# A change to a kernel

A Trainium2 kernel in raw Bass. Each change is traced through the code before it is run; then its result is given, and at the end why.

## The inputs

The reference program's inputs, by name, type and shape:

~~~text
x: float32 [12500, 32]
src: int32 [212500]
dst: int32 [212500]
edge_attr_10: float32 [212500, 10]
edge_attr_3: float32 [212500, 3]
edge_weight: float32 [212500]
L0_gnn_W1: float32 [10, 16]
L0_gnn_W2: float32 [16, 896]
L1_gnn_weight: float32 [32, 32]
L2_gnn_W: float32 [64, 32]
L2_gnn_b: float32 [32]
L3_gnn_W1: float32 [64, 32, 32]
L3_gnn_R1: float32 [32, 32]
L3_gnn_b1: float32 [32]
L3_gnn_g1: float32 [32]
L3_gnn_be1: float32 [32]
L3_gnn_W2: float32 [64, 32, 32]
L3_gnn_R2: float32 [32, 32]
L3_gnn_b2: float32 [32]
L3_gnn_g2: float32 [32]
L3_gnn_be2: float32 [32]
L3_gnn_W3: float32 [64, 32, 32]
L3_gnn_R3: float32 [32, 32]
L3_gnn_b3: float32 [32]
L3_gnn_g3: float32 [32]
L3_gnn_be3: float32 [32]
~~~

## The kernel

This version passes the check below. Parts that the changes do not touch are left out, as marked.

~~~python
from contextlib import ExitStack
import concourse.bass as bass
from concourse import mybir
F32 = mybir.dt.float32
I32 = mybir.dt.int32
ALU = mybir.AluOpType
ACT = mybir.ActivationFunctionType
AX_X = mybir.AxisListType.X
P = 128
J = 8
GROUP = P * J
U = 4
W = 128
C = 32
NODES = 12500
NP, NB = 125, 100
EDGES = 212500
TRIPS = -(-EDGES // (GROUP * U))
NG = TRIPS * U
EPAD = NG * GROUP
# ... lines 21 to 23 left out
AGG = NODES + 12 + W
HID, OUTS = 16, 48
FEATS = 2 * C + 16
# ... lines 27 to 31 left out
def group_rows(dram, width):
    if width == 1:
        return dram.rearrange("(g p j) -> g p j", p=P, j=J)
    return dram.rearrange("(g p j) w -> g p (j w)", p=P, j=J)
class Maker:
    def __init__(self, nc, ctx):
        self.nc, self.ctx = nc, ctx
    def sb(self, name, shape, dt=F32):
        return self.ctx.enter_context(self.nc.sbuf_tensor(name, shape, dt))
    def ps(self, name, shape):
        return self.ctx.enter_context(self.nc.psum_tensor(name, shape, F32))
    def sem(self, name):
        return self.nc.alloc_semaphore(name=name)
class Chain:
    def __init__(self, eng, sem):
        self.eng, self.sem, self.n = eng, sem, 0
    def do(self, ins):
        self.n += 1
        ins.then_inc(self.sem, 1)
        self.eng.wait_ge(self.sem, self.n)
def bc(ap, shape, axis):
    return ap.unsqueeze(axis).broadcast_to(shape)
def stage_windows(nc, ctx, dst, dstrel_d, base_d, passes_d, iota_c, ident):
# ... lines 55 to 65 left out
    loaded, made, stored, spanned, zeroed, kept = (m.sem(n) for n in (
        "win_loaded", "win_made", "win_stored", "win_spanned", "win_zeroed", "win_kept"))
    ready = m.sem("win_ready")
    with nc.Block() as block:
# ... lines 70 to 91 left out
        def _(dve):
            chain = Chain(dve, made)
            rel = dstf[:, :].rearrange("s (g e) -> s g e", g=2)
# ... lines 95 to 107 left out
def stage_edge_geometry(nc, ctx, attr3, unit_d, basis_d):
# ... lines 109 to 120 left out
    loaded, vec_done, act_done, consts = (m.sem(n) for n in ("geo_loaded", "geo_vec", "geo_act", "geo_consts"))
# ... lines 122 to 126 left out
    with nc.Block() as block:
# ... lines 128 to 156 left out
        def _(dve):
            chain = Chain(dve, vec_done)
            for c in range(CH):
# ... lines 160 to 163 left out
                dve.tensor_reduce(norm2[:, :], sq[:, :, :], AX_X, ALU.add).then_inc(squared, 1)
# ... lines 165 to 176 left out
                dve.sem_inc(basis_ready, 1)
def stage_layernorm(nc, ctx, tag, x, h, table):
# ... lines 179 to 185 left out
    with nc.Block() as block:
        @block.vector
        def _(dve):
# ... lines 189 to 194 left out
            dve.tensor_scalar(var[:, :], var[:, :], 1.0 / C, LN_EPS, ALU.mult, ALU.add).then_inc(varied, 1)
# ... lines 196 to 204 left out
        def _(sp):
# ... lines 206 to 208 left out
            if table.shape[0] > NODES:
                sp.dma_start(table[DUMP:DUMP + 1, :], h[0:1, 0, :]).then_inc(stored, 16)
            sp.wait_ge(stored, 16 + 16 * (table.shape[0] > NODES))
def set_up_scatter(dve, chain, agg, rows, nodes_row, iota_c, base_sb, base_loaded):
    chain.do(dve.memset(base_sb[:, 0:1], 0))
    chain.do(dve.memset(agg[0:rows, :], 0.0))
    chain.do(dve.tensor_copy(nodes_row[:, :], iota_c[:, :]))
    dve.wait_ge(base_loaded, 32)
def window_of(dve, agg, rows, base_sb, index):
    start = dve.value_load(base_sb[0:1, bass.ds(index, 1)], min_val=0, max_val=DUMP)
    return agg[0:rows, bass.ds(start, W)]
# ... lines 220 to 226 stand in the diff
def load_windows(sp, base_sb, passes_sb, base_d, passes_d, base_loaded):
    sp.dma_start(base_sb[0:1, 1:NG + 1], base_d.rearrange("(a s) -> a s", a=1)).then_inc(base_loaded, 16)
# ... lines 229 to 242 stand in the diff
    passes_sb = m_.sb("passes_sb" + tag, [1, 1], I32)
    partial = m_.ps("partial" + tag, [P, 512])
    loaded = [m_.sem(f"loaded{b}" + tag) for b in range(U)]
# ... lines 246 to 254 stand in the diff
            load_windows(sp, base_sb, passes_sb, base_d, passes_d, base_loaded)
            with sp.Fori(0, number_of_passes(sp, passes_sb, base_loaded)) as p:
                with sp.Fori(0, TRIPS) as it:
                    for b in range(U):
                        sp.wait_ge(added, (p * TRIPS + it) * U + b + 1)
                        sp.dma_start(idx[b][:, :], src_v[bass.ds(it * U + b, 1)].rearrange("a p j -> (a p) j"))\
# ... lines 261 to 275 stand in the diff
                                out=got[b][:, j, 0:C], out_offset=None, in_=table[:, :],
                                in_offset=bass.IndirectOffsetOnAxis(ap=idx[b][:, j:j + 1], axis=0))\
                                .then_inc(gathered[b], 16)
# ... lines 279 to 301 stand in the diff
                        dve.tensor_tensor(window, window, partial[0:rows, 0:W], ALU.add).then_inc(added, 1)
# ... lines 303 to 319 stand in the diff
    m_ = Maker(nc, ctx)
    K12 = 16
    idx = [m_.sb(f"idx{b}" + tag, [P, J], I32) for b in range(U)]
    rel = [m_.sb(f"rel{b}" + tag, [P, J]) for b in range(U)]
    bas = [m_.sb(f"bas{b}" + tag, [P, J, 20]) for b in range(U)]
    got = [m_.sb(f"got{b}" + tag, [P, J, C]) for b in range(U)]
    xk = [m_.sb(f"xk{b}" + tag, [P, J, 4, C]) for b in range(2)]
    xkT = [m_.sb(f"xkT{b}" + tag, [P, J, P]) for b in range(2)]
    prod = [m_.sb(f"prod{b}" + tag, [P, K12, C]) for b in range(PROD)]
# ... lines 329 to 334 stand in the diff
    turned = [m_.ps(f"turned{h}" + tag, [P, 512]) for h in range(2)]
    ys = [m_.ps(f"ys{r}" + tag, [P, 512]) for r in range(YR3)]
# ... lines 337 to 345 stand in the diff
    with nc.Block() as block:
        @block.sync
        def _(sp):
            load_windows(sp, base_sb, passes_sb, base_d, passes_d, base_loaded)
            sp.dma_start(wt[:, :, :], weight.rearrange("(k q) c o -> (q c) k o", q=4)).then_inc(weight_loaded, 16)
            def load(b, g):
                sp.dma_start(idx[b][:, :], src_v[g].rearrange("a p j -> (a p) j")).then_inc(loaded[b], 16)
                sp.dma_start(rel[b][:, :], rel_v[g].rearrange("a p j -> (a p) j")).then_inc(loaded[b], 16)
                sp.dma_start(bas[b][:, :, :].rearrange("p j w -> p (j w)"),
                             bas_v[g].rearrange("a p j -> (a p) j")).then_inc(loaded[b], 16)
            passes = number_of_passes(sp, passes_sb, base_loaded)
            with sp.Fori(0, passes) as p:
# ... lines 358 to 365 stand in the diff
            def gather(b, uses):
                pool.wait_ge(loaded[b], uses * (16 * LOADS))
                pool.sem_inc(started, 1)
                for j in range(J):
                    pool.indirect_dma_start(
                        out=got[b][:, j, :], out_offset=None, in_=table[:, :],
                        in_offset=bass.IndirectOffsetOnAxis(ap=idx[b][:, j:j + 1], axis=0))\
                        .then_inc(gathered[b], 16)
            passes = number_of_passes(pool, passes_sb, base_loaded)
            with pool.Fori(0, passes) as p:
                with pool.Fori(0, TRIPS) as it:
                    for b in range(U):
                        gather(b, p * TRIPS + it + 1)
            gather(0, passes * TRIPS + 1)
# ... lines 380 to 396 stand in the diff
            def scale_features(uses, b):
                dve.wait_ge(loaded[b], uses * (16 * LOADS))
                dve.wait_ge(gathered[b], uses * (16 * J))
# ... lines 400 to 408 stand in the diff
            with dve.Fori(0, passes) as p:
                dve.memset(msg[1][:, :, :], 0.0)
                dve.memset(onehot[1][:, :, :], 0.0).then_inc(cleared, 1)
                with dve.Fori(0, TRIPS) as it:
                    for b in range(U):
                        k = dve.snap(p * TRIPS + it + 1)
                        m = (k - 1) * U + b + 1
# ... lines 416 to 423 stand in the diff
                                dve.tensor_tensor(prod[j % PROD][:, :, :],
                                                  ys[j % YR3][:, :].rearrange("p (k o) -> p k o", o=C),
                                                  bc(bas[b][:, j, 4:20], [P, K12, C], 2), ALU.mult)\
                                   .then_inc(y_free, 1)
                            if j >= 1:
                                dve.wait_ge(y_free, t + j + YR3)
                                ins = dve.tensor_reduce(msg[b % 2][:, j - 1, :],
# ... lines 431 to 467 stand in the diff
                        m = pe.snap((p * TRIPS + it) * U + b + 1)
                        t = pe.snap((m - 1) * J)
                        for j in range(J):
                            if j % 4 == 0:
                                pe.wait_ge(turned_kept, m * 2 - 1 + j // 4)
                            pe.wait_ge(y_free, t + j + 1)
# ... lines 474 to 486 stand in the diff
    CV = 24
    HH = HID // 2
    idx = [m_.sb(f"p_idx{b}", [P, J], I32) for b in range(U)]
    idt = [m_.sb(f"p_idt{b}", [P, J], I32) for b in range(U)]
    rel = [m_.sb(f"p_rel{b}", [P, J]) for b in range(U)]
# ... lines 492 to 494 left out
    got = [m_.sb(f"p_got{b}", [P, J, FEATS]) for b in range(U)]
# ... lines 496 to 504 left out
    vo = m_.sb("p_vo", [P, J, 8, 3])
    msg = [m_.sb(f"p_msg{b}", [P, J, C]) for b in range(2)]
    onehot = [m_.sb(f"p_onehot{b}", [P, J, W]) for b in range(2)]
    wt = m_.sb("p_wt", [FEATS, HID, OUTS])
    w2s = m_.sb("p_w2s", [HID, 7, P])
# ... lines 510 to 515 stand in the diff
    turned = [m_.ps(f"p_turned{h}", [P, 512]) for h in range(2)]
    small = m_.ps("p_small", [P, 512])
    ys = [m_.ps(f"p_ys{r}", [P, 2, 512]) for r in range(YR0)]
# ... lines 519 to 528 stand in the diff
    wt_d = nc.dram_tensor("wt_laid_d", (FEATS, HID, OUTS), F32).ap()
    views = [group_rows(src, 1), group_rows(dst, 1), group_rows(dstrel_d, 1), group_rows(edge_weight, 1),
             group_rows(unit_d, 3), group_rows(attr10, 10)]
    LOADS = len(views)
    (A_S, B_S, A_G, B_G, WC, WD, WE), SC_C, SC_E, SC_V = range(7), 7, 8, 9
# ... lines 534 to 536 left out
    with nc.Block() as block:
        @block.sync
        def _(sp):
            load_windows(sp, base_sb, passes_sb, base_d, passes_d, base_loaded)
            sp.dma_start(w2s[:, :, :].rearrange("h i u -> h (i u)"), W2).then_inc(w_loaded, 16)
            for j in range(J):
                sp.wait_ge(w_zeroed, 2)
                sp.dma_start(w1b[10 * j:10 * j + 10, j, :], W1).then_inc(w1_loaded, 16)
            sp.dma_start(wt_d.rearrange("f h o -> f (h o)"), zero[:, :]).then_inc(w_laid, 16)
            sp.dma_start(w2_d[:, 0:7].rearrange("h i u w -> h (i u w)"),
                         W2).then_inc(w_laid, 16)
            sp.wait_ge(w_scaled, 3)
            sp.dma_start(w2_d[:, 7:10].rearrange("h i u w -> h (i u w)"),
                         wsc[:, :, :].rearrange("h i u -> h (i u)")).then_inc(w_laid, 16)
            sp.wait_ge(w_laid, 48)
            blocks = 0
            for half in range(2):
# ... lines 554 to 558 left out
                for row, step, part, col in parts:
                    sp.dma_start(wt_d[row:row + 7 * step + 1:step, :, col:col + 8],
                                 w2_d[:, part, u, :].rearrange("h u w -> u h w")).then_inc(w_laid, 16)
                    blocks += 1
            sp.wait_ge(w_laid, 48 + 16 * blocks)
            sp.dma_start(wt[:, :, :].rearrange("f h o -> f (h o)"), wt_d.rearrange("f h o -> f (h o)"))\
              .then_inc(wt_loaded, 16)
            def load(b, g):
                for buf, view in zip((idx[b][:, :], idt[b][:, :], rel[b][:, :], nrm[b][:, :],
                                      uni[b][:, :, :].rearrange("p j w -> p (j w)"), emb[b][:, :]), views):
                    sp.dma_start(buf, view[g].rearrange("a p j -> (a p) j")).then_inc(loaded[b], 16)
            passes = number_of_passes(sp, passes_sb, base_loaded)
            with sp.Fori(0, passes) as p:
# ... lines 572 to 579 stand in the diff
            pool.memset(zero[:, :], 0.0).then_inc(w_zeroed, 1)
            pool.memset(w1b[:, :, :], 0.0).then_inc(w_zeroed, 1)
            def gather(b, uses):
                pool.wait_ge(loaded[b], uses * (16 * LOADS))
                pool.sem_inc(started, 1)
                for j in range(J):
                    for half, ix in enumerate((idx, idt)):
                        pool.indirect_dma_start(
                            out=got[b][:, j, C * half:C * half + C], out_offset=None, in_=table[:, :],
                            in_offset=bass.IndirectOffsetOnAxis(ap=ix[b][:, j:j + 1], axis=0))\
                            .then_inc(gathered[b], 16)
            passes = number_of_passes(pool, passes_sb, base_loaded)
            with pool.Fori(0, passes) as p:
                with pool.Fori(0, TRIPS) as it:
                    for b in range(U):
                        gather(b, p * TRIPS + it + 1)
            gather(0, passes * TRIPS + 1)
# ... lines 597 to 602 stand in the diff
                    act.activation(gotT[b][:, 4 * h:4 * h + 4, :].rearrange("p j e -> p (j e)"),
                                   turned[h][0:FEATS, :], ACT.Copy).then_inc(turned_kept, 1)
                act.wait_ge(emb_turned, m)
                act.activation(embT[:, :], small[0:J * 10, 0:P], ACT.Copy).then_inc(emb_kept, 1)
                act.wait_ge(hid_ready, m)
                act.activation(hid[b][:, :, :].rearrange("p j h -> p (j h)"), small[:, P:P + J * HID], ACT.Relu,
                               scale=2.0 ** 0.5 / 10.0 ** 0.5 / 16.0 ** 0.5).then_inc(hid_kept, 1)
            act.wait_ge(w_loaded, 16)
# ... lines 611 to 621 stand in the diff
                           .then_inc(squashed, 1)
        @block.vector
        def _(dve):
            def make_feats(uses, b, m):
                dve.wait_ge(loaded[b], uses * (16 * LOADS))
                dve.wait_ge(gathered[b], uses * (32 * J))
                for half in range(2):
                    dve.tensor_tensor(nv[b % 2][:, :, half, :, :],
                                      got[b][:, :, C * half + 8:C * half + C].rearrange("p j (u i) -> p j u i", i=3),
                                      bc(uni[b][:, :, :], [P, J, 8, 3], 2), ALU.mult).then_inc(feat_parts, 1)
                dve.wait_ge(feat_parts, m * 2)
                dve.tensor_reduce(got[b][:, :, 2 * C:FEATS], nv[b % 2][:, :, :, :, :].rearrange("p j a u i -> p j (a u) i"),
                                  AX_X, ALU.add).then_inc(feats, 1)
            chain = Chain(dve, setup)
            dve.wait_ge(w_loaded, 16)
# ... lines 637 to 646 stand in the diff
                dve.memset(msg[1][:, :, :], 0.0)
                dve.memset(onehot[1][:, :, :], 0.0).then_inc(cleared, 1)
                with dve.Fori(0, TRIPS) as it:
                    for b in range(U):
                        k = dve.snap(p * TRIPS + it + 1)
                        m = dve.snap((k - 1) * U + b + 1)
# ... lines 653 to 655 left out
                        dve.tensor_scalar(nrm_g[:, :], nrm[b][:, :], TANH_GAIN, None, ALU.mult).then_inc(post, 1)
                        for j in range(J + 1):
                            if j < J:
                                if j == 0:
                                    dve.wait_ge(hid_kept, m)
                                dve.wait_ge(y_ready, t + j + 1)
                                dve.tensor_tensor(prod[j % PROD][:, :, :].rearrange("p (a h) o -> p a h o", a=2),
                                                  ys[j % YR0][:, :, 0:HH * OUTS]
                                                  .rearrange("p a (h o) -> p a h o", o=OUTS),
                                                  bc(hid[b % 2][:, j, :].rearrange("p (a h) -> p a h", a=2),
                                                     [P, 2, HH, OUTS], 3), ALU.mult).then_inc(y_free, 1)
                            if j >= 1:
                                dve.wait_ge(y_free, t + j + YR0)
# ... lines 669 to 682 stand in the diff
                        dve.wait_ge(squashed, m)
                        dve.tensor_tensor(gate[:, :, :], act_sg[b % 2][:, :, 8:16],
                                          bc(nrm_g[:, :], [P, J, 8], 2), ALU.mult).then_inc(post, 1)
                        dve.wait_ge(post, m * 4 - 2)
                        dve.tensor_tensor(vo[:, :, :, :], vo[:, :, :, :],
                                          outs[b % 2][:, :, CV:OUTS].rearrange("p j (i u) -> p j u i", i=3),
                                          ALU.add).then_inc(post, 1)
                        dve.tensor_tensor(msg[b % 2][:, :, 0:8], act_sg[b % 2][:, :, 0:8],
                                          bc(nrm_g[:, :], [P, J, 8], 2), ALU.mult)
                        dve.wait_ge(post, m * 4)
                        dve.tensor_tensor(msg[b % 2][:, :, 8:C].rearrange("p j (u i) -> p j u i", i=3),
                                          vo[:, :, :, :], bc(gate[:, :, :], [P, J, 8, 3], 3), ALU.mult)\
# ... lines 695 to 718 stand in the diff
                pe.wait_ge(emb_kept, m)
                pe.matmul(small[:, P:P + J * HID], embT[:, :], w1b[:, :, :].rearrange("r j h -> r (j h)"),
                          start=True, stop=True).then_inc(hid_ready, 1)
# ... lines 722 to 729 stand in the diff
                with pe.Fori(0, TRIPS) as it:
                    for b in range(U):
                        m = pe.snap((p * TRIPS + it) * U + b + 1)
                        t = pe.snap((m - 1) * J)
                        for j in range(J):
                            if j % 4 == 0:
                                pe.wait_ge(turned_kept, m * 2 - 1 + j // 4)
                            pe.wait_ge(y_free, t + j + 1)
                            for a in range(2):
                                ins = pe.matmul(ys[j % YR0][:, a, 0:HH * OUTS], gotT[b % 2][:, j, :],
# ... lines 740 to 754 stand in the diff
        ins = pe.matmul(out[0:NP, C * i:C * i + C], agg[0:C, b:b + NB * (NP - 1) + 1:NB], rhs,
                        start=True, stop=True)
    return ins
BLOCKS = 16
GROUPS = [(b, min(BLOCKS, NB - b)) for b in range(0, NB, BLOCKS)]
def stage_add_product(nc, ctx, tag, x, agg, weight, ident):
    m_ = Maker(nc, ctx)
    w = m_.sb("ap_w" + tag, [C, C])
    bank = [m_.ps(f"ap_bank{i}" + tag, [P, 512]) for i in range(2)]
    loaded, multiplied, added = (m_.sem(n + tag) for n in ("ap_loaded", "ap_multiplied", "ap_added"))
    with nc.Block() as block:
# ... lines 766 to 770 left out
        def _(pe):
            if weight is not None:
                pe.wait_ge(loaded, 16)
            for n, (b0, count) in enumerate(GROUPS):
                if n >= 2:
                    pe.wait_ge(added, n - 1)
# ... lines 777 to 779 left out
        def _(dve):
            for n, (b0, count) in enumerate(GROUPS):
                dve.wait_ge(multiplied, n + 1)
                xs = x[:, b0:b0 + count, :].rearrange("p b c -> p (b c)")
                dve.tensor_tensor(xs, xs, bank[n % 2][0:NP, 0:C * count], ALU.add).then_inc(added, 1)
def stage_scatter(nc, ctx, table, src, dst, edge_weight, sums_d, iota_c, ident):
    m_ = Maker(nc, ctx)
# ... lines 787 to 789 left out
    val = [m_.sb(f"sc_val{b}", [P, J]) for b in range(U)]
    got = [m_.sb(f"sc_got{b}", [P, J, C]) for b in range(U)]
    msg = [m_.sb(f"sc_msg{b}", [P, J, C]) for b in range(2)]
    srcf = [m_.sb(f"sc_srcf{b}", [P, J]) for b in range(2)]
    same = [m_.sb(f"sc_same{b}", [P, J, P]) for b in range(2)]
    before = [m_.sb(f"sc_before{b}", [P, J, P]) for b in range(2)]
# ... lines 796 to 804 left out
    loaded = [m_.sem(f"sc_loaded{b}") for b in range(U)]
    gathered = [m_.sem(f"sc_gathered{b}") for b in range(U)]
# ... lines 807 to 812 left out
    LOADS = len(views)
    STEPS = 4
    with nc.Block() as block:
# ... lines 816 to 925 left out
        def _(pe):
            with pe.Fori(0, TRIPS) as it:
                for b in range(U):
                    m = pe.snap(it * U + b + 1)
                    pe.wait_ge(floated, m)
                    for j in range(J):
                        ins = pe.matmul(srcs[j // 4][:, P * (j % 4):P * (j % 4) + P],
# ... lines 933 to 937 left out
                    for j in range(J):
                        ins = pe.matmul(totals[b % 2][:, C * j:C * j + C], same[b % 2][:, j, :],
                                        msg[b % 2][:, j, :], start=True, stop=True)
                    ins.then_inc(totalled, 1)
def stage_scattered_product(nc, ctx, sums_d, weight, x, z, part, ident):
    m_ = Maker(nc, ctx)
    Q = P // C
    diag = m_.sb("sp_diag", [P, Q, C])
    zT = [m_.sb(f"sp_zT{i}", [P, 512]) for i in range(2)]
    turned = [m_.ps(f"sp_turned{i}", [P, 512]) for i in range(2)]
    own = [m_.ps(f"sp_own{i}", [P, 512]) for i in range(2)]
    zeroed, laid, first, turned_ready, turned_kept, own_ready, added, summed = (m_.sem("sp_" + n) for n in (
        "zeroed", "laid", "first", "turned", "kept", "own", "added", "summed"))
    loaded = [m_.sem(f"sp_loaded{k}") for k in range(TABLES)]
    flat = lambda a: a[:, :, :].rearrange("p b c -> p (b c)")
    with nc.Block() as block:
# ... lines 954 to 985 left out
        def _(pe):
            pe.wait_ge(laid, 16 * Q)
            pe.wait_ge(summed, TABLES - 1)
            for n, (b0, count) in enumerate(GROUPS):
                if n >= 2:
                    pe.wait_ge(added, n - 1)
                for i in range(count // Q):
                    ins = pe.transpose(turned[n % 2][:, NP * i:NP * i + NP],
# ... lines 994 to 997 left out
                for i in range(count // Q):
                    ins = pe.matmul(own[n % 2][0:NP, P * i:P * i + P], zT[n % 2][:, NP * i:NP * i + NP],
# ... lines 1000 to 1002 left out
    m_ = Maker(nc, ctx)
    kept, loaded, made = (m_.sem(n) for n in ("cnt_kept", "cnt_loaded", "cnt_made"))
# ... lines 1005 to 1016 left out
def stage_combine(nc, ctx, tag, agg, agg_weight, rcnt, h, self_weight, bias, y, ident):
    m_ = Maker(nc, ctx)
    Q = P // C
# ... lines 1020 to 1023 left out
    bank = [m_.ps(f"co_bank{i}" + tag, [P, 512]) for i in range(2)]
    turned = [m_.ps(f"co_turned{i}" + tag, [P, 512]) for i in range(2)]
    own = [m_.ps(f"co_own{i}" + tag, [P, 512]) for i in range(2)]
    zeroed, loaded, multiplied, turned_ready, turned_kept, own_ready, combined, steps = (
        m_.sem(n + tag) for n in ("co_zeroed", "co_loaded", "co_multiplied", "co_turned", "co_kept",
                                  "co_own", "co_combined", "co_steps"))
    loads = Q + 1 + (agg_weight is not None)
    with nc.Block() as block:
# ... lines 1032 to 1050 left out
        def _(pe):
            pe.wait_ge(loaded, 16 * loads)
            for n, (b0, count) in enumerate(GROUPS):
                if n >= 2:
                    pe.wait_ge(combined, n - 1)
                for i in range(count // Q):
                    ins = pe.transpose(turned[n % 2][:, NP * i:NP * i + NP],
# ... lines 1058 to 1063 left out
                for i in range(count // Q):
                    ins = pe.matmul(own[n % 2][0:NP, P * i:P * i + P], hT[n % 2][:, NP * i:NP * i + NP],
# ... lines 1066 to 1089 left out
def stage_batchnorm(nc, ctx, tag, y, h, leaky, gain, shift, table, x, out):
    m_ = Maker(nc, ctx)
# ... lines 1092 to 1098 left out
    zeroed, loaded, partial, totalled, varied, rooted, made, ready, stored = (m_.sem(n + tag) for n in (
# ... lines 1100 to 1103 left out
    with nc.Block() as block:
# ... lines 1105 to 1128 left out
        def _(dve):
# ... lines 1130 to 1140 left out
            dve.tensor_reduce(part[:, 1, :], sq[:, :, :].rearrange("p b c -> p c b"), AX_X, ALU.add)\
               .then_inc(partial, 1)
            dve.wait_ge(totalled, 2)
            dve.tensor_scalar(stat[:, 1, :], totals[0:NP, 1, 0:C], LN_EPS, None, ALU.add).then_inc(varied, 1)
# ... lines 1145 to 1149 left out
            last = dve.tensor_tensor(h[:, :, :], h[:, :, :], bc(srow[0:NP, :], full, 1), ALU.add)
            if table is None:
                chain.do(last)
                last = dve.tensor_tensor(flat(h), flat(h), flat(x), ALU.add)
            last.then_inc(ready, 1)
def stage_load(nc, ctx, x_in, x):
    loaded = Maker(nc, ctx).sem("x_loaded")
# ... lines 1157 to 1162 left out
def gnn_kernel(nc, x_in, src, dst, attr10, attr3, edge_weight, W1, W2, L1_weight, L2_W, L2_b, spline, out):
    def dram(name, shape, dt=F32):
        return nc.dram_tensor(name, shape, dt).ap()
    dstrel_d = dram("dstrel_d", (EPAD,))
    base_d = dram("base_d", (NG,), I32)
    passes_d = dram("passes_d", (1,), I32)
# ... lines 1169 to 1172 left out
    tables = [dram(f"table{i}", (NODES + (i <= 1), C)) for i in range(6)]
    with ExitStack() as ctx:
        m_ = Maker(nc, ctx)
        ident = m_.sb("ident", [P, P])
        iota_c = m_.sb("iota_c", [P, W])
        def stage(build, *args):
            with nc.cleanup_on_exit(), ExitStack() as local:
                build(nc, local, *args)
            nc.all_engine_barrier()
# ... lines 1182 to 1188 left out
        agg = m_.sb("agg", [C + 1, AGG])
        stage(stage_load, x_in, x)
        stage(stage_layernorm, "_0", x, h, tables[0])
        stage(stage_tensor_product, tables[0], src, dst, dstrel_d, unit_d, attr10, edge_weight, W1, W2, agg,
              iota_c, ident, base_d, passes_d)
        stage(stage_add_product, "_0", x, agg, None, ident)
        stage(stage_layernorm, "_1", x, h, tables[1])
# ... lines 1196 to 1202 stand in the diff
        stage(stage_layernorm, "_3", x, h, tables[3])
        for l, (Wl, Rl, bl, gl, bel) in enumerate(spline):
            tag = f"_s{l}"
            stage(stage_spline, tag, tables[3 + l], src, dstrel_d, basis_d, Wl, agg, iota_c, ident, base_d, passes_d)
            stage(stage_combine, tag, agg, None, rcnt, h, Rl, bl, y, ident)
            stage(stage_batchnorm, tag, y, h, l < 2, gl, bel, tables[4 + l] if l < 2 else None, x, out)
_INS = ["x", "src", "dst", "edge_attr_10", "edge_attr_3", "edge_weight", "L0_gnn_W1", "L0_gnn_W2",
        "L1_gnn_weight", "L2_gnn_W", "L2_gnn_b"] + [f"L3_gnn_{n}{l}" for l in (1, 2, 3) for n in ("W", "R", "b", "g", "be")]
def kernel(**inputs):
# ... lines 1212 to 1218 left out
    for name in _INS:
# ... lines 1220 to 1223 left out
        args.append(nc.dram_tensor(f"in_{name}_dram", a.shape, _mybir.dt.from_np(a.dtype), kind="ExternalInput").ap())
# ... lines 1225 to 1229 left out
~~~

## The check

Each version is built for the chip and then run in the instruction-level simulator with its race detector on. The run must end, and the outputs must be finite and agree with the reference within bounds. A version can fail by a data race, a semaphore race, a deadlock, NaN or inf, wrong values, a read of memory that it has not written, or a refusal by the build. The simulator fills memory that was never written with NaN and refuses most reads of bytes that still belong to an earlier tile. The race detector takes semaphore waits and drains, with what follows from them, as order. Queue order serves between TensorE's matmuls and transposes, except in the row-tile case below; on another engine it does not order a compute instruction's write after an earlier compute instruction's read, whatever the distance. It also counts as data races, when nothing orders them, two engines on one PSUM bank and 32-partition quadrant, reads included; two matmuls from different row tiles of one tiling mode into one bank and quadrant; and two Pool instructions in which different Q7 cores both read or both write the same 16 partitions, the cores being counted from each operand's start partition. A wait on an engine's compute instruction covers its earlier compute instructions. Most reads of SBUF or PSUM bytes last written under another tensor's name are refused, padding included.

## Change 1, to the kernel above

~~~diff
--- before.py
+++ after.py
@@ -220,7 +220,7 @@
 def next_pass(dve, nodes_row, base_sb, moved, p):
     dve.tensor_scalar(nodes_row[:, :], nodes_row[:, :], float(W), None, ALU.add).then_inc(moved, 1)
     dve.tensor_scalar(base_sb[:, :], base_sb[:, :], float(W), float(DUMP), ALU.add, ALU.min).then_inc(moved, 1)
-    dve.wait_ge(moved, 2 * p + 2)
+    dve.wait_ge(moved, 2 * p + 4)
 def number_of_passes(eng, passes_sb, loaded):
     eng.wait_ge(loaded, 32)
     return eng.value_load(passes_sb[0:1, 0:1], min_val=0, max_val=NODES // W + 1) + 1
@@ -229,14 +229,14 @@
     sp.dma_start(passes_sb[:, :], passes_d.rearrange("(a s) -> a s", a=1)).then_inc(base_loaded, 16)
 def bcast_nodes(nodes_row):
     return nodes_row[:, :].unsqueeze(1).broadcast_to([P, J, W])
-def stage_spmm(nc, ctx, tag, table, src, dstrel_d, value, agg, iota_c, base_d, passes_d, ones_row):
+def stage_neighbour_sum(nc, ctx, table, src, dstrel_d, agg, iota_c, base_d, passes_d):
     m_ = Maker(nc, ctx)
-    rows = C + 1 if ones_row else C
+    tag = "_n"
+    rows = C + 1
+    LOADS = 2
     idx = [m_.sb(f"idx{b}" + tag, [P, J], I32) for b in range(U)]
     rel = [m_.sb(f"rel{b}" + tag, [P, J]) for b in range(U)]
-    val = [m_.sb(f"val{b}" + tag, [P, J]) for b in range(U)]
     got = [m_.sb(f"got{b}" + tag, [P, J, C + 1]) for b in range(U)]
-    msg = [m_.sb(f"msg{b}" + tag, [P, J, C]) for b in range(2)]
     onehot = [m_.sb(f"onehot{b}" + tag, [P, J, W]) for b in range(2)]
     nodes_row = m_.sb("nodes_row" + tag, [P, W])
     base_sb = m_.sb("base_sb" + tag, [1, NG + 1], I32)
@@ -246,9 +246,7 @@
     gathered = [m_.sem(f"gathered{b}" + tag) for b in range(U)]
     base_loaded, started, selected, summed, added, moved, setup = (m_.sem(n + tag) for n in (
         "base_loaded", "started", "selected", "summed", "added", "moved", "setup"))
-    loads = 3 if value is not None else 2
     src_v, rel_v = group_rows(src, 1), group_rows(dstrel_d, 1)
-    val_v = group_rows(value, 1) if value is not None else None
     with nc.Block() as block:
         @block.sync
         def _(sp):
@@ -261,15 +259,12 @@
                           .then_inc(loaded[b], 16)
                         sp.dma_start(rel[b][:, :], rel_v[bass.ds(it * U + b, 1)].rearrange("a p j -> (a p) j"))\
                           .then_inc(loaded[b], 16)
-                        if value is not None:
-                            sp.dma_start(val[b][:, :], val_v[bass.ds(it * U + b, 1)]
-                                         .rearrange("a p j -> (a p) j")).then_inc(loaded[b], 16)
         @block.gpsimd
         def _(pool):
             with pool.Fori(0, number_of_passes(pool, passes_sb, base_loaded)) as p:
                 with pool.Fori(0, TRIPS) as it:
                     for b in range(U):
-                        pool.wait_ge(loaded[b], (p * TRIPS + it + 1) * (16 * loads))
+                        pool.wait_ge(loaded[b], (p * TRIPS + it + 1) * (16 * LOADS))
                         pool.sem_inc(started, 1)
                         for j in range(J):
                             pool.indirect_dma_start(
@@ -279,23 +274,19 @@
         @block.vector
         def _(dve):
             chain = Chain(dve, setup)
-            if ones_row:
-                for b in range(U):
-                    chain.do(dve.memset(got[b][:, :, C:C + 1], 1.0))
+            for b in range(U):
+                chain.do(dve.memset(got[b][:, :, C:C + 1], 1.0))
             set_up_scatter(dve, chain, agg, rows, nodes_row, iota_c, base_sb, base_loaded)
             dve.sem_inc(added, U)
+            dve.sem_inc(moved, 2)
             with dve.Fori(0, number_of_passes(dve, passes_sb, base_loaded)) as p:
                 with dve.Fori(0, TRIPS) as it:
                     for b in range(U):
                         k = dve.snap(p * TRIPS + it + 1)
                         m = (k - 1) * U + b + 1
-                        dve.wait_ge(loaded[b], k * (16 * loads))
+                        dve.wait_ge(loaded[b], k * (16 * LOADS))
                         dve.tensor_tensor(onehot[b % 2][:, :, :], bcast_nodes(nodes_row),
                                           bc(rel[b][:, :], [P, J, W], 2), ALU.is_equal).then_inc(selected, 1)
-                        if value is not None:
-                            dve.wait_ge(gathered[b], k * (16 * J))
-                            dve.tensor_tensor(msg[b % 2][:, :, :], got[b][:, :, 0:C],
-                                              bc(val[b][:, :], [P, J, C], 2), ALU.mult).then_inc(selected, 1)
                         window = window_of(dve, agg, rows, base_sb, it * U + b + 1)
                         dve.wait_ge(summed, m)
                         dve.wait_ge(added, m + U - 1)
@@ -303,17 +294,14 @@
                 next_pass(dve, nodes_row, base_sb, moved, p)
         @block.tensor
         def _(pe):
-            each = 2 if value is not None else 1
             with pe.Fori(0, number_of_passes(pe, passes_sb, base_loaded)) as p:
                 with pe.Fori(0, TRIPS) as it:
                     for b in range(U):
                         k = pe.snap(p * TRIPS + it + 1)
-                        pe.wait_ge(selected, ((k - 1) * U + b + 1) * each)
-                        if value is None:
-                            pe.wait_ge(gathered[b], k * (16 * J))
+                        pe.wait_ge(selected, (k - 1) * U + b + 1)
+                        pe.wait_ge(gathered[b], k * (16 * J))
                         for j in range(J):
-                            rowsT = msg[b % 2][:, j, :] if value is not None else got[b][:, j, 0:rows]
-                            ins = pe.matmul(partial[0:rows, 0:W], rowsT, onehot[b % 2][:, j, :],
+                            ins = pe.matmul(partial[0:rows, 0:W], got[b][:, j, 0:rows], onehot[b % 2][:, j, :],
                                             start=(j == 0), stop=(j == J - 1))
                         ins.then_inc(summed, 1)
 def stage_spline(nc, ctx, tag, table, src, dstrel_d, basis_d, weight, agg, iota_c, ident, base_d, passes_d):
@@ -329,6 +317,8 @@
     msg = [m_.sb(f"msg{b}" + tag, [P, J, C]) for b in range(2)]
     onehot = [m_.sb(f"onehot{b}" + tag, [P, J, W]) for b in range(2)]
     wt = m_.sb("wt" + tag, [P, K12, C])
+    dist = [m_.sb(f"dist{b}" + tag, [P, J, W]) for b in range(2)]
+    one = m_.sb("one" + tag, [P, 1])
     nodes_row = m_.sb("nodes_row" + tag, [P, W])
     base_sb = m_.sb("base_sb" + tag, [1, NG + 1], I32)
     passes_sb = m_.sb("passes_sb" + tag, [1, 1], I32)
@@ -337,9 +327,9 @@
     partial = m_.ps("partial" + tag, [P, 512])
     loaded = [m_.sem(f"loaded{b}" + tag) for b in range(U)]
     gathered = [m_.sem(f"gathered{b}" + tag) for b in range(U)]
-    (base_loaded, weight_loaded, started, scaled, turned_ready, turned_kept, y_ready, y_free, reduced,
+    (base_loaded, weight_loaded, started, distant, selected, scaled, turned_ready, turned_kept, y_ready, y_free, reduced,
      cleared, summed, added, moved, setup) = (m_.sem(n + tag) for n in (
-        "base_loaded", "weight_loaded", "started", "scaled", "turned_ready", "turned_kept", "y_ready",
+        "base_loaded", "weight_loaded", "started", "distant", "selected", "scaled", "turned_ready", "turned_kept", "y_ready",
         "y_free", "reduced", "cleared", "summed", "added", "moved", "setup"))
     src_v, rel_v, bas_v = group_rows(src, 1), group_rows(dstrel_d, 1), group_rows(basis_d, 20)
     LOADS = 3
@@ -358,8 +348,10 @@
                 with sp.Fori(0, TRIPS) as it:
                     for b in range(U):
                         sp.wait_ge(reduced, ((p * TRIPS + it) * U + b + 1) * J)
+                        sp.wait_ge(selected, (p * TRIPS + it) * U + b + 1)
                         load(b, bass.ds(it * U + b, 1))
             sp.wait_ge(reduced, (passes * NG + 1) * J)
+            sp.wait_ge(selected, passes * NG + 1)
             load(0, slice(0, 1))
         @block.gpsimd
         def _(pool):
@@ -380,17 +372,31 @@
             pool.wait_ge(gathered[0], (passes * TRIPS + 1) * (16 * J))
         @block.scalar
         def _(act):
+            def select(b, k, m, g):
+                act.wait_ge(loaded[b], k * (16 * LOADS))
+                for j in range(J):
+                    ins = act.activation(dist[b % 2][:, j, :], nodes_row[:, :], ACT.Abs,
+                                         bias=rel[b][:, j:j + 1], scale=-1.0)
+                ins.then_inc(distant, 1)
+                act.wait_ge(distant, m)
+                act.wait_ge(summed, g)
+                act.activation(onehot[b % 2][:, :, :], dist[b % 2][:, :, :], ACT.Relu, bias=one[:, 0:1],
+                               scale=-1.0).then_inc(selected, 1)
             def keep_turned(m, b):
                 for h in range(2):
                     act.wait_ge(turned_ready, m * 2 + h - 1)
                     act.activation(xkT[b][:, 4 * h:4 * h + 4, :].rearrange("p j e -> p (j e)"), turned[h][:, :],
                                    ACT.Copy).then_inc(turned_kept, 1)
             passes = number_of_passes(act, passes_sb, base_loaded)
+            act.sem_inc(selected, U)
             keep_turned(1, 0)
             with act.Fori(0, passes) as p:
+                act.wait_ge(moved, 2 * p + 2)
                 with act.Fori(0, TRIPS) as it:
                     for b in range(U):
-                        m = (p * TRIPS + it) * U + b + 1
+                        k = act.snap(p * TRIPS + it + 1)
+                        m = act.snap((k - 1) * U + b + 1)
+                        select(b, k, m, p + m)
                         keep_turned(m + 1, (b + 1) % 2)
         @block.vector
         def _(dve):
@@ -400,9 +406,11 @@
                 dve.tensor_tensor(xk[b % 2][:, :, :, :], bc(got[b][:, :, :], [P, J, 4, C], 2),
                                   bc(bas[b][:, :, 0:4], [P, J, 4, C], 3), ALU.mult).then_inc(scaled, 1)
             chain = Chain(dve, setup)
+            chain.do(dve.memset(one[:, :], 1.0))
             set_up_scatter(dve, chain, agg, C, nodes_row, iota_c, base_sb, base_loaded)
             dve.sem_inc(reduced, U * J)
             dve.sem_inc(added, 1)
+            dve.sem_inc(moved, 2)
             dve.sem_inc(y_free, YR3)
             passes = number_of_passes(dve, passes_sb, base_loaded)
             scale_features(1, 0)
@@ -416,8 +424,6 @@
                         t = dve.snap((m - 1) * J)
                         g = dve.snap(p + m)
                         scale_features(k + (1 if b == U - 1 else 0), (b + 1) % U)
-                        dve.tensor_tensor(onehot[b % 2][:, :, :], bcast_nodes(nodes_row),
-                                          bc(rel[b][:, :], [P, J, W], 2), ALU.is_equal)
                         for j in range(J + 1):
                             if j < J:
                                 dve.wait_ge(y_ready, t + j + 1)
@@ -431,37 +437,39 @@
                                                         prod[(j - 1) % PROD][:, :, :].rearrange("p k o -> p o k"),
                                                         AX_X, ALU.add)
                                 ins.then_inc(reduced, 1)
-                            if j == J - 2:
-                                window = window_of(dve, agg, C, base_sb, it * U + b)
-                                dve.wait_ge(summed, g)
-                                dve.wait_ge(added, g)
-                                dve.tensor_tensor(window, window, partial[0:C, 0:W], ALU.add)\
-                                   .then_inc(added, 1)
+                        window = window_of(dve, agg, C, base_sb, it * U + b)
+                        dve.wait_ge(summed, g + 1)
+                        dve.wait_ge(added, g)
+                        dve.tensor_tensor(window, window, partial[0:C, 0:W], ALU.add).then_inc(added, 1)
                 last = dve.snap((p + 1) * (NG + 1))
                 window = window_of(dve, agg, C, base_sb, NG)
-                dve.wait_ge(summed, last)
+                dve.wait_ge(summed, last + 1)
                 dve.wait_ge(added, last)
                 dve.tensor_tensor(window, window, partial[0:C, 0:W], ALU.add).then_inc(added, 1)
                 next_pass(dve, nodes_row, base_sb, moved, p)
         @block.tensor
         def _(pe):
-            def turn(m, b, h):
+            def turn(m, b, tiles):
                 pe.wait_ge(scaled, m)
-                for j in range(4):
-                    ins = pe.transpose(turned[h][:, P * j:P * j + P],
-                                       xk[b % 2][:, 4 * h + j, :, :].rearrange("p k c -> p (k c)"), ident[:, :])
-                ins.then_inc(turned_ready, 1)
-            def sums(b, m, p):
+                for j in tiles:
+                    ins = pe.transpose(turned[j // 4][:, P * (j % 4):P * (j % 4) + P],
+                                       xk[b % 2][:, j, :, :].rearrange("p k c -> p (k c)"), ident[:, :])
+                    if j % 4 == 3:
+                        ins.then_inc(turned_ready, 1)
+            def sums(b, m, p, tiles):
                 pe.wait_ge(cleared, p + 1)
+                pe.wait_ge(selected, m + U)
                 pe.wait_ge(reduced, m * J + U * J)
-                for j in range(J):
+                pe.wait_ge(added, p + m + 1)
+                for j in tiles:
                     ins = pe.matmul(partial[0:C, 0:W], msg[b % 2][:, j, :], onehot[b % 2][:, j, :],
                                     start=(j == 0), stop=(j == J - 1))
-                ins.then_inc(summed, 1)
+                    if j == J - 1:
+                        ins.then_inc(summed, 1)
             passes = number_of_passes(pe, passes_sb, base_loaded)
             pe.wait_ge(weight_loaded, 16)
-            turn(1, 0, 0)
-            turn(1, 0, 1)
+            pe.sem_inc(summed, 1)
+            turn(1, 0, range(J))
             with pe.Fori(0, passes) as p:
                 with pe.Fori(0, TRIPS) as it:
                     for b in range(U):
@@ -474,13 +482,13 @@
                             pe.matmul(ys[j % YR3][:, :], xkT[b % 2][:, j, :],
                                       wt[:, :, :].rearrange("p k o -> p (k o)"), start=True, stop=True)\
                               .then_inc(y_ready, 1)
-                            if j == 1:
-                                turn(m + 1, b + 1, 0)
-                            if j == 3:
-                                sums(b + 1, m - 1, p)
-                            if j == 5:
-                                turn(m + 1, b + 1, 1)
-                sums(U - 1, (p + 1) * NG, p)
+                            if j % 4 < 2:
+                                at = j - j // 4 * 2
+                                turn(m + 1, b + 1, range(2 * at, 2 * at + 2))
+                            else:
+                                at = j - 2 - j // 4 * 2
+                                sums(b + 1, m - 1, p, range(2 * at, 2 * at + 2))
+                sums(U - 1, (p + 1) * NG, p, range(J))
 def stage_tensor_product(nc, ctx, table, src, dst, dstrel_d, unit_d, attr10, edge_weight, W1, W2, agg, iota_c,
                          ident, base_d, passes_d):
     m_ = Maker(nc, ctx)
@@ -510,6 +518,8 @@
     wsc = m_.sb("p_wsc", [HID, 3, P])
     zero = m_.sb("p_zero", [FEATS, HID * OUTS])
     w1b = m_.sb("p_w1b", [J * 10, J, HID])
+    dist = [m_.sb(f"p_dist{b}", [P, J, W]) for b in range(2)]
+    one = m_.sb("p_one", [P, 1])
     nodes_row = m_.sb("p_nodes_row", [P, W])
     base_sb = m_.sb("p_base_sb", [1, NG + 1], I32)
     passes_sb = m_.sb("p_passes_sb", [1, 1], I32)
@@ -519,10 +529,10 @@
     partial = m_.ps("p_partial", [P, 512])
     loaded = [m_.sem(f"p_loaded{b}") for b in range(U)]
     gathered = [m_.sem(f"p_gathered{b}") for b in range(U)]
-    (base_loaded, w_loaded, w1_loaded, w_scaled, w_zeroed, w_laid, wt_loaded, started, feats, feat_parts, turned_ready,
+    (base_loaded, w_loaded, w1_loaded, w_scaled, w_zeroed, w_laid, wt_loaded, started, distant, selected, feats, feat_parts, turned_ready,
      turned_kept, emb_turned, emb_kept, hid_ready, hid_kept, y_ready, y_free, reduced, squashed, post,
      grouped, cleared, summed, added, moved, setup) = (m_.sem("p_" + n) for n in (
-        "base_loaded", "w_loaded", "w1_loaded", "w_scaled", "w_zeroed", "w_laid", "wt_loaded", "started", "feats", "feat_parts",
+        "base_loaded", "w_loaded", "w1_loaded", "w_scaled", "w_zeroed", "w_laid", "wt_loaded", "started", "distant", "selected", "feats", "feat_parts",
         "turned_ready", "turned_kept", "emb_turned", "emb_kept", "hid_ready", "hid_kept", "y_ready", "y_free",
         "reduced", "squashed", "post", "grouped", "cleared", "summed", "added", "moved", "setup"))
     w2_d = nc.dram_tensor("w2_scaled_d", (HID, 7 + 3, 16, 8), F32).ap()
@@ -572,8 +582,10 @@
                 with sp.Fori(0, TRIPS) as it:
                     for b in range(U):
                         sp.wait_ge(grouped, (p * TRIPS + it) * U + b + 1)
+                        sp.wait_ge(selected, (p * TRIPS + it) * U + b + 1)
                         load(b, bass.ds(it * U + b, 1))
             sp.wait_ge(grouped, passes * NG + 1)
+            sp.wait_ge(selected, passes * NG + 1)
             load(0, slice(0, 1))
         @block.gpsimd
         def _(pool):
@@ -597,6 +609,16 @@
             pool.wait_ge(gathered[0], (passes * TRIPS + 1) * (32 * J))
         @block.scalar
         def _(act):
+            def select(b, k, m, g):
+                act.wait_ge(loaded[b], k * (16 * LOADS))
+                for j in range(J):
+                    ins = act.activation(dist[b % 2][:, j, :], nodes_row[:, :], ACT.Abs,
+                                         bias=rel[b][:, j:j + 1], scale=-1.0)
+                ins.then_inc(distant, 1)
+                act.wait_ge(distant, m)
+                act.wait_ge(summed, g)
+                act.activation(onehot[b % 2][:, :, :], dist[b % 2][:, :, :], ACT.Relu, bias=one[:, 0:1],
+                               scale=-1.0).then_inc(selected, 1)
             def keep_turned(m, b):
                 for h in range(2):
                     act.wait_ge(turned_ready, m * 2 + h - 1)
@@ -611,11 +633,15 @@
             act.activation(wsc[:, 0, :], w2s[:, WC, :], ACT.Copy, scale=PW_V).then_inc(w_scaled, 1)
             act.activation(wsc[:, 1, :], w2s[:, WE, :], ACT.Copy, scale=PW_V * 1.5 ** 0.5).then_inc(w_scaled, 1)
             passes = number_of_passes(act, passes_sb, base_loaded)
+            act.sem_inc(selected, U)
             keep_turned(1, 0)
             with act.Fori(0, passes) as p:
+                act.wait_ge(moved, 2 * p + 2)
                 with act.Fori(0, TRIPS) as it:
                     for b in range(U):
-                        m = act.snap((p * TRIPS + it) * U + b + 1)
+                        k = act.snap(p * TRIPS + it + 1)
+                        m = act.snap((k - 1) * U + b + 1)
+                        select(b, k, m, p + m)
                         keep_turned(m + 1, (b + 1) % 2)
                         act.wait_ge(reduced, m * J)
                         act.activation(act_sg[b % 2][:, :, :], outs[b % 2][:, :, 0:16], ACT.Tanh, scale=PW_S)\
@@ -637,10 +663,12 @@
             chain.do(dve.tensor_scalar(wsc[:, 2, :], w2s[:, WD, :], PW_V * 3.0 ** -0.5, None, ALU.mult))
             chain.do(dve.tensor_scalar(w2s[:, A_S, :], w2s[:, WE, :], -PW_V * 6.0 ** -0.5, None, ALU.mult))
             dve.tensor_tensor(wsc[:, 2, :], wsc[:, 2, :], w2s[:, A_S, :], ALU.add).then_inc(w_scaled, 1)
+            chain.do(dve.memset(one[:, :], 1.0))
             set_up_scatter(dve, chain, agg, C, nodes_row, iota_c, base_sb, base_loaded)
             dve.sem_inc(grouped, U)
             dve.sem_inc(y_free, YR0)
             dve.sem_inc(added, 1)
+            dve.sem_inc(moved, 2)
             passes = number_of_passes(dve, passes_sb, base_loaded)
             make_feats(1, 0, 1)
             with dve.Fori(0, passes) as p:
@@ -669,14 +697,10 @@
                                 dve.tensor_reduce(outs[b % 2][:, j - 1, :],
                                                   prod[(j - 1) % PROD][:, :, :].rearrange("p h o -> p o h"),
                                                   AX_X, ALU.add).then_inc(reduced, 1)
-                            if j == J - 1:
-                                window = window_of(dve, agg, C, base_sb, it * U + b)
-                                dve.wait_ge(summed, g)
-                                dve.wait_ge(added, g)
-                                dve.tensor_tensor(window, window, partial[0:C, 0:W], ALU.add)\
-                                   .then_inc(added, 1)
-                        dve.tensor_tensor(onehot[b % 2][:, :, :], bcast_nodes(nodes_row),
-                                          bc(rel[b][:, :], [P, J, W], 2), ALU.is_equal)
+                        window = window_of(dve, agg, C, base_sb, it * U + b)
+                        dve.wait_ge(summed, g + 1)
+                        dve.wait_ge(added, g)
+                        dve.tensor_tensor(window, window, partial[0:C, 0:W], ALU.add).then_inc(added, 1)
                         dve.wait_ge(reduced, t + J)
                         dve.tensor_tensor(vo[:, :, :, :], bc(outs[b % 2][:, :, 16:24], [P, J, 8, 3], 3),
                                           bc(uni[b][:, :, :], [P, J, 8, 3], 2), ALU.mult).then_inc(post, 1)
@@ -695,24 +719,28 @@
                            .then_inc(grouped, 1)
                 last = dve.snap((p + 1) * (NG + 1))
                 window = window_of(dve, agg, C, base_sb, NG)
-                dve.wait_ge(summed, last)
+                dve.wait_ge(summed, last + 1)
                 dve.wait_ge(added, last)
                 dve.tensor_tensor(window, window, partial[0:C, 0:W], ALU.add).then_inc(added, 1)
                 next_pass(dve, nodes_row, base_sb, moved, p)
         @block.tensor
         def _(pe):
-            def turn(m, b, h):
+            def turn(m, b, tiles):
                 pe.wait_ge(feats, m)
-                for j in range(4):
-                    ins = pe.transpose(turned[h][0:FEATS, P * j:P * j + P], got[b][:, 4 * h + j, :], ident[:, :])
-                ins.then_inc(turned_ready, 1)
-            def sums(b, m, p):
+                for j in tiles:
+                    ins = pe.transpose(turned[j // 4][0:FEATS, P * (j % 4):P * (j % 4) + P], got[b][:, j, :],
+                                       ident[:, :])
+                    if j % 4 == 3:
+                        ins.then_inc(turned_ready, 1)
+            def sums(b, m, p, tiles):
                 pe.wait_ge(cleared, p + 1)
+                pe.wait_ge(selected, m + U)
                 pe.wait_ge(grouped, m + U)
-                for j in range(J):
+                for j in tiles:
                     ins = pe.matmul(partial[0:C, 0:W], msg[b % 2][:, j, :], onehot[b % 2][:, j, :],
                                     start=(j == 0), stop=(j == J - 1))
-                ins.then_inc(summed, 1)
+                    if j == J - 1:
+                        ins.then_inc(summed, 1)
             def turn_emb(m, b):
                 pe.transpose(small[0:J * 10, 0:P], emb[b][:, :], ident[:, :]).then_inc(emb_turned, 1)
             def hidden(m):
@@ -722,8 +750,8 @@
             passes = number_of_passes(pe, passes_sb, base_loaded)
             pe.wait_ge(w1_loaded, 16 * J)
             pe.wait_ge(wt_loaded, 16)
-            turn(1, 0, 0)
-            turn(1, 0, 1)
+            pe.sem_inc(summed, 1)
+            turn(1, 0, range(J))
             turn_emb(1, 0)
             hidden(1)
             with pe.Fori(0, passes) as p:
@@ -740,15 +768,17 @@
                                                 wt[:, HH * a:HH * a + HH, :].rearrange("f h o -> f (h o)"),
                                                 start=True, stop=True)
                             ins.then_inc(y_ready, 1)
-                            if j == 2:
-                                sums(b + 1, m - 1, p)
-                                turn(m + 1, (b + 1) % U, 0)
+                            if j % 4 < 2:
+                                at = j - j // 4 * 2
+                                turn(m + 1, (b + 1) % U, range(2 * at, 2 * at + 2))
+                            else:
+                                at = j - 2 - j // 4 * 2
+                                sums(b + 1, m - 1, p, range(2 * at, 2 * at + 2))
                             if j == 5:
-                                turn(m + 1, (b + 1) % U, 1)
                                 turn_emb(m + 1, (b + 1) % U)
                             if j == 6:
                                 hidden(m + 1)
-                sums(U - 1, (p + 1) * NG, p)
+                sums(U - 1, (p + 1) * NG, p, range(J))
 def node_product(pe, out, agg, b0, count, rhs):
     for i in range(count):
         b = b0 + i
@@ -1196,7 +1226,7 @@
         stage(stage_scatter, tables[1], src, dst, edge_weight, sums_d, iota_c, ident)
         stage(stage_scattered_product, sums_d, L1_weight, x, h, (y, z), ident)
         stage(stage_layernorm, "_2", x, h, tables[2])
-        stage(stage_spmm, "_2", tables[2], src, dstrel_d, None, agg, iota_c, base_d, passes_d, True)
+        stage(stage_neighbour_sum, tables[2], src, dstrel_d, agg, iota_c, base_d, passes_d)
         stage(stage_count, agg, count_d, rcnt)
         stage(stage_combine, "_2", agg, L2_W[C:2 * C, :], rcnt, h, L2_W[0:C, :], L2_b, y, ident)
         stage(stage_relu_add, x, y)
~~~

### Trace

1. Hunks in order.
 - `next_pass`: wait becomes `2 * p + 4`.
 - `stage_spmm` becomes `stage_neighbour_sum`: `val`, `msg` and `each` go; `rows = C + 1`, `LOADS = 2`; `moved` is pre-raised by 2.
 - Spline: new SBUF `dist` and `one`, new semaphores `distant` and `selected`. SP also waits on `selected`. ScalarE builds `onehot`. VectorE loses `is_equal` and its window add moves after the j loop with `summed` one higher. TensorE splits `turn` and `sums` into tile pairs, adds waits on `selected` and `added`, and pre-raises `summed` by 1.
 - Tensor product: the same, with `grouped` in place of `reduced` and no `added` wait in `sums`.
 - Caller: `stage_neighbour_sum`.

2. `moved`. All three callers of `next_pass` gain `dve.sem_inc(moved, 2)`. After pass p the count is 2 + 2(p+1) = 2p+4, so pass 0 waits for 4 and gets 4. ScalarE's `act.wait_ge(moved, 2 * p + 2)` is met at p=0 by the 2 alone, and at p=1 only by both `next_pass` instructions. Consistent.

3. Neighbour sum. PE's wait `selected >= m` is met by the one-hot of group m, which VectorE issues after the window add of m-1, so it covers the read of `partial`. The one-hot of m overwrites the buffer of m-2; VectorE waited `summed >= m-1` before. PE waits `gathered[b]` itself, and the ones column is written by `chain.do` memsets before the first `selected`. This is the old ones-row path with constants folded in.

4. Tile split arithmetic, J=8.
 - j=0: at=0, turn 0,1. j=1: turn 2,3. j=2: at=0, sums 0,1. j=3: sums 2,3. j=4: at=4-2=2, turn 4,5. j=5: turn 6,7. j=6: at=6-2-2=2, sums 4,5. j=7: sums 6,7.
 - Every tile comes once; `turned_ready` rises at tiles 3 and 7, `summed` at tile 7.
 - Bank `turned[0]` is rewritten at j=0 after `turned_kept >= 2m-1`, and `turned[1]` at j=4 after `>= 2m`. Both are ScalarE's completed reads for group m, so no bank conflict.
 - Does interleaving break the accumulation in `partial`? Per the Trainium skill on PSUM, `first_mm` clears bits in its own 2 KiB bank only; `ys`, `turned` and `small` are other tensors of whole banks. The sum survives.

5. `summed`, offset by one. Group m-1 is summed in PE's loop m. With 1 at the start, after loop m the count is 1+p+m.
 - VectorE waits g+1 = p+m+1: exact. After the pass's closing sums the count is 1+(p+1)(NG+1) = `last + 1`: exact.
 - ScalarE's Relu for m waits p+m, which is sums(m-2) done, the last reader of `onehot[b % 2]`. For m=1: 1, from `sem_inc`. For m=2: 2, the zero sums over `onehot[1]`; these waited `cleared`, so VectorE's memset precedes ScalarE's write. For pass 1, m=NG+1=209: 210 = 1+208+1, which includes the closing sums.
 - VectorE's memset of `onehot[1]` in pass 1 follows its wait for `last + 1`, hence the last PE read and the Relu behind it.

6. `dist` on ScalarE, where order on the queue does not protect a write after a read. Can Abs of m overwrite `dist[b % 2]` while Relu of m-2 reads it? In select(m-1), `act.wait_ge(distant, m - 1)` waits on Abs instructions issued after Relu(m-2), and such a wait covers earlier instructions of that engine. Closed. Abs to Relu within m is closed by `act.wait_ge(distant, m)`, the increment sitting on the eighth Abs.

7. Values and legality. Abs computes |rel - node|; Relu computes max(0, 1 - dist), which is 1 at equality and 0 at any other integer distance. The Trainium skill gives func(scale*in+bias) with [128,1] pointer biases; `rel[b][:, j:j+1]` and `one[:, 0:1]` are such. It also lists relu and abs as fillers of every table set. `one` and `nodes_row` are written through `chain.do` before `moved` reaches 2, and ScalarE waits for that.
 `nodes_row` is rewritten in `next_pass` after VectorE saw `last + 1`; the closing sums waited `selected >= (p+1)*NG + U`, so every Abs has finished.

8. `rel` reuse. SP's load for group m waits `selected >= m`. With U=4 pre-raised by ScalarE, that means m-4 Relus, thus select(m-4), the previous reader. Groups 1..4 need 1..4 and get 4. The final reload into buffer 0 waits passes*NG+1, i.e. group passes*NG-3, the last user of buffer 0. The same chain keeps an early later increment of `loaded[b]` from meeting ScalarE's wait for k.

9. `partial` against VectorE.
 - Spline sums(m-1) waits `added >= p+m`: 1 initial plus the adds through loop m-1. First trip: 1, met.
 - The product has no such wait. Can PE overwrite `partial` during the window add of m-1? `pe.wait_ge(grouped, m + U)`, called with m-1, waits for the message product at the end of VectorE's iteration m-1, issued after that window add; the wait covers it. At a pass start `grouped` is already met, but `cleared >= p+1` belongs to a memset issued after the closing add. Closed.

10. Message buffers. Spline's reduce into `msg[b % 2]` for m follows VectorE's wait in m-1 for p+m, i.e. sums(m-2). The product's message writes follow the wait in m itself. Moving the adds out of the j loop also moved waits: `prod` is guarded by the kept `y_free` waits within the j loop, whose steady-state distance is unchanged; the value of PROD is left out. In the product, the next write of `vo` follows `wait_ge(reduced, t + J)` and the next `nrm_g` follows `make_feats`'s own waits if that call stands in the omitted lines, unaltered by the diff.

11. Deadlock, spline loop m. PE j=0 needs keep_turned(m), which ScalarE did in iteration m-1 after a select needing only loop m-2. The turn needs `scaled` m+1, VectorE's first act in iteration m. Sums(m-1) needs select(m-1), `reduced` and `added` of iteration m-1, all earlier. VectorE's window add needs PE's j=7, whose `y_free` comes from products already issued. No cycle.
 Product: sums(m-1) at j=2 needs `grouped` of m-1, hence `squashed` m-1. ScalarE gives it after keep_turned(m), fed by PE's loop m-1 through `hidden(m)` at j=6. Then turn(m+1) at j=0 needs feats m+1. That call is in lines left out; the passing code also needed it before PE's j=2, and VectorE's ring products cannot finish without PE passing j=0. With YR0 slots, PE j=2 allowed up to three products first; if `make_feats` stood before the j loop, as the printed line order (before `nrm_g`) allows, the wait is met. Its place inside the j loop is excluded, since that loop is printed.
 At the pass end, the closing sums need select((p+1)*NG), needing only loop (p+1)*NG-1. No cycle.

12. Space. `dist` adds 8 KiB per partition in each of two stages; a total cannot be formed, but the large printed buffers (`agg` about 50 KiB, product `got` 10 KiB) leave no sign of a limit near. No PSUM is added.

13. Weighing. No fault was found. The riskiest new access is ScalarE's Relu into `onehot`, shared with VectorE's memset and PE's reads; `act.wait_ge(summed, g)` with the pre-raised `summed` closes it. The leftover risk lies in omitted lines such as PROD and `make_feats`. The forecast is a pass.

Verdict before the run: it passes the check (chance of passing: 85 in 100).

### Result

The version passed the check.

## Why change 1 passed

A near version failed with a data race:

~~~text
PsumBankConflict: PSUM bank conflict (core 0): PE WRITE(partial_s0) and the earlier DVE READ(partial_s0) both use PSUM bank 6, partitions 0-31, and nothing orders them: the earlier instruction is DVE instruction #11601 and engine PE is only synchronized with DVE instructions through #11600.
Prior Instruction I-5145 : DVE TensorTensor out=[dt.float32@agg_set:R[DVE_tmp_5148][[12640, 32], [1, 128]]] in=[dt.float32@agg_set:R[DVE_tmp_5148][[12640, 32], [1, 128]], dt.float32@partial_s0_set:[[512, 32], [1, 128]]] op=AluOpType.add  update:S[added_s0]++1
[cut]
~~~

From that version to this one:

~~~diff
--- before.py
+++ after.py
@@ -461,4 +461,5 @@
                 pe.wait_ge(selected, m + U)
                 pe.wait_ge(reduced, m * J + U * J)
+                pe.wait_ge(added, p + m + 1)
                 for j in tiles:
                     ins = pe.matmul(partial[0:C, 0:W], msg[b % 2][:, j, :], onehot[b % 2][:, j, :],
~~~

In the spline, TensorE refills `partial` while VectorE may still be adding the previous sum out of it. The old add stood at `if j == J - 2:`, before the last two reduces, so `pe.wait_ge(reduced, m * J + U * J)` covered it. The change moves the add behind the j loop, after the last reduce, and that wait no longer reaches it.

`pe.wait_ge(added, p + m + 1)` does. Called with m-1 it asks for p + m: the initial 1 plus every add through iteration m-1, closing adds of earlier passes included. On the first trip it asks for 1, which is met.

The near version lacks that line. Its message names the write of `partial_s0` by PE against the DVE add `#11601`, with PE synchronized only through `#11600`, likely the last reduce. Both use bank 6, partitions 0-31.

The tensor product needs no such line: there `grouped` is raised after the add, and `cleared` covers the pass start.

The deciding rule comes from the check and the message: a wait on an engine's compute instruction covers that instruction and its earlier compute instructions, not a later one. The Trainium skill's PSUM page adds that two engines on one bank and quadrant at once raise `PSUM_COLLISION`. Neither version's behaviour on a chip was run.

The trace in hindsight. Step 9 decided it: it asks for `added >= p+m`, counts 1 on the first trip, and separately closes the product through `grouped` and `cleared`. It does not say that `reduced` stopped covering the moved add, and step 13 calls the Relu into `onehot` the riskiest access instead.

One false step: 11, "the passing code also needed it before PE's j=2". There `turn` ran under `if j == 2:`, after that trip's products, so it was needed before j=3.

Steps 10 and 11 rested on left-out lines (PROD, the `make_feats` call), and step 12 guessed at space. The pass settles that the build had room and that the simulated run ended with no race reported.

To carry over. When a VectorE read of PSUM is moved behind the instruction whose semaphore TensorE waits on before overwriting that bank, check that some TensorE wait still counts the moved read itself or a later VectorE compute instruction, at the first trip and at pass boundaries.
